# A change to a kernel

A Trainium2 kernel in Tile for eight cores. Each change is traced through the code before it is run; then its result is given, and at the end why.

## The inputs

From the reference program:

~~~python
kernel_name = 'mk_seq_preln_d1_jaxref_r8_60642f'
_drawn_inputs = setup_float32
def setup_float32(seed: int=0):
    np.random.seed(seed)
    _w = jnp.asarray
    def _L0_attn_setup():
        import jax, jax.numpy as jnp
        import numpy as np
        COSINE_SIM_SCALE = 8.0
        LN_EPS = 1e-05
        HEADS = 8
        def _l2norm(t, eps=1e-12):
            return t * jax.lax.rsqrt(jnp.sum(t * t, axis=-1, keepdims=True) + eps)
        key = jax.random.key(0)
        k1, k2, k3 = jax.random.split(key, 3)
        b, n, dim = (2, 256, 128)
        inner = 64
        return {'x': jax.random.normal(k1, (b, n, dim), dtype=jnp.float32), 'ln_w': jnp.ones((dim,), dtype=jnp.float32), 'ln_b': jnp.zeros((dim,), dtype=jnp.float32), 'w_qkv': jax.random.normal(k2, (dim, 3 * inner), dtype=jnp.float32) * 0.02, 'w_out': jax.random.normal(k3, (inner, dim), dtype=jnp.float32) * 0.02}
    _L0_attn_in = _L0_attn_setup()
    def _L0_ffn_setup():
        import jax, jax.numpy as jnp
        import numpy as np
        D, H, O, E, TOPK = (128, 512, 128, 8, 2)
        B, S = (4, 128)
        key = jax.random.key(0)
        ks = jax.random.split(key, 12)
        std = 0.02
        return {'hidden_states': jax.random.normal(ks[0], (B, S, D), dtype=jnp.float32), 'norm_weight': jnp.ones((D,), dtype=jnp.float32), 'router_w': jax.random.normal(ks[1], (E, D), dtype=jnp.float32) * std, 'sw1': jax.random.normal(ks[2], (D, H), dtype=jnp.float32) * (1.0 / np.sqrt(D)), 'sb1': jnp.zeros((H,), dtype=jnp.float32), 'sw2': jax.random.normal(ks[3], (H, O), dtype=jnp.float32) * (1.0 / np.sqrt(H)), 'sb2': jnp.zeros((O,), dtype=jnp.float32), 'ew1': jax.random.normal(ks[4], (E, D, H), dtype=jnp.float32) * (1.0 / np.sqrt(D)), 'eb1': jnp.zeros((E, H), dtype=jnp.float32), 'ew2': jax.random.normal(ks[5], (E, H, O), dtype=jnp.float32) * (1.0 / np.sqrt(H)), 'eb2': jnp.zeros((E, O), dtype=jnp.float32)}
    _L0_ffn_in = _L0_ffn_setup()
    _d = {'L0_attn_x': _L0_attn_in['x'], 'L0_attn_ln_w': _L0_attn_in['ln_w'], 'L0_attn_ln_b': _L0_attn_in['ln_b'], 'L0_attn_w_qkv': _L0_attn_in['w_qkv'], 'L0_attn_w_out': _L0_attn_in['w_out'], 'L0_ffn_norm_weight': _L0_ffn_in['norm_weight'], 'L0_ffn_router_w': _L0_ffn_in['router_w'], 'L0_ffn_sw1': _L0_ffn_in['sw1'], 'L0_ffn_sb1': _L0_ffn_in['sb1'], 'L0_ffn_sw2': _L0_ffn_in['sw2'], 'L0_ffn_sb2': _L0_ffn_in['sb2'], 'L0_ffn_ew1': _L0_ffn_in['ew1'], 'L0_ffn_eb1': _L0_ffn_in['eb1'], 'L0_ffn_ew2': _L0_ffn_in['ew2'], 'L0_ffn_eb2': _L0_ffn_in['eb2']}
    _x0 = _d['L0_attn_x']
    _d['L0_attn_x'] = jax.random.normal(jax.random.fold_in(jax.random.key(0), 1), (32, 256, 128), dtype=_x0.dtype)
    del _x0
    return _d
def setup_float32(seed=0):
    import zlib
    import numpy as np
    out = dict(_drawn_inputs(seed))
    spreads = {'L0_attn_ln_w': (1.0, 0.2),
     'L0_attn_ln_b': (0.0, 0.277),
     'L0_ffn_norm_weight': (1.0, 0.2),
     'L0_ffn_sb1': (0.0, 0.1),
     'L0_ffn_sb2': (0.0, 0.1),
     'L0_ffn_eb1': (0.0, 0.1),
     'L0_ffn_eb2': (0.0, 0.1)}
    factors = {}
    for name, (base, spread) in spreads.items():
        noise = np.random.default_rng([zlib.crc32(name.encode()), seed]).standard_normal(out[name].shape)
        drawn = base * np.exp(spread * noise) if base else spread * noise
        out[name] = jnp.asarray(drawn.astype(out[name].dtype))
    for name, factor in factors.items():
        out[name] = (out[name] * factor).astype(out[name].dtype)
    return out
def setup_inputs():
    return {k: jnp.asarray(v).astype(jnp.bfloat16) for k, v in setup_float32(0).items()}
~~~

## The kernel

This version passes the check below. Parts that the changes do not touch are left out, as marked.

~~~python
from concourse import mybir
import concourse.bass as bass
from concourse.masks import make_identity
ACT = mybir.ActivationFunctionType
ALU = mybir.AluOpType
AX = mybir.AxisListType
F32 = mybir.dt.float32
BF = mybir.dt.bfloat16
LIMIT = 1.5
def input_shard_spec():
    return {"L0_attn_x": (("core_a", "core_b", "hbm"), None, None)}
class Buf:
    def __init__(self, make=None, ring=None):
        self.make, self.ring = make, ring
        self.writers, self.readers = [], []
# ... lines 16 to 29 stand in the diff
            deps.update(b.writers)
        for b in w:
            deps.update(b.readers)
            if not b.writers and b.make is not None:
                o.new.append(b)
        for b in r:
            b.readers.append(o)
        for b in w:
            b.writers.append(o)
        o.deps, o.bufs, o.order = deps, list(r) + list(w), list(order)
        self.ops.append(o)
        return o
    def run(self, t0, floor=None):
        todo, self.ops = self.ops, []
        for k in (floor or {}):
            self.free[k] = max(self.free.get(k, t0), floor[k])
        waiting = list(todo)
        order = []
        while waiting:
            cand = []
            for o in waiting:
                est = t0
                ok = all(d.start is not None for d in o.order)
                if not ok:
                    continue
                for d in o.deps:
# ... lines 56 to 62 stand in the diff
                    if b.ring is None:
                        continue
                    log = self.ring_log.setdefault(b.ring, [])
                    n = self.slots[b.ring]
                    if len(log) >= n:
                        for u in log[-n].writers + log[-n].readers:
                            if u.start is None:
                                ok = False
                                break
                            est = max(est, u.end + 0.2)
                    if not ok:
                        break
                if not ok:
# ... lines 76 to 82 stand in the diff
            assert cand, "plan is stuck"
            first = min(cand, key=lambda c: (c[0][1], c[1].prio))
# ... lines 85 to 95 stand in the diff
            waiting.remove(o)
            order.append(o)
            for b in o.new:
                b.t = b.make()
            fn()
        return max(o.end for o in order)
def kernel(tc, ins, outs):
    nc = tc.nc
    out = outs[0]
    x_d = ins["L0_attn_x"]
# ... lines 106 to 112 stand in the diff
        hp = st.enter_context(tc.sbuf_pool(name="hid", bufs=5))
        fb = st.enter_context(tc.sbuf_pool(name="fall", bufs=2))
        dp = st.enter_context(tc.tile_pool(name="dram", bufs=NB, space=bass.MemoryType.DRAM))
        pools = {"s": (st.enter_context(tc.psum_pool(name="ps_s", bufs=2)), 2),
                 "a": (st.enter_context(tc.psum_pool(name="ps_a", bufs=2)), 2),
                 "h": (st.enter_context(tc.psum_pool(name="ps_h", bufs=3)), 3),
                 "y": (st.enter_context(tc.psum_pool(name="ps_y", bufs=1)), 1)}
        pl = Plan()
        for k, (_, n) in pools.items():
# ... lines 122 to 124 left out
        def sb(shape, dt, nm):
            uid[0] += 1
            nm = f"{nm}_{uid[0]}"
            return Buf(lambda: cp.tile(shape, dt, name=nm))
        def ps(shape, dt, nm, tag):
            pool = pools[tag][0]
            return Buf(lambda: pool.tile(shape, dt, name=nm, tag=tag), ring=tag)
        def mm(cols, n=1, ghz=1.95):
            return n * max(cols / ghz / 1e3, 0.03)
        x_sb = cp.tile([P, NB, 2, D], BF, name="x_sb")
        rowa = cp.tile([2, D], BF, name="rowa")
        rowb = cp.tile([1 + E, D], BF, name="rowb")
        wqkv = cp.tile([D, 192], BF, name="wqkv")
        w1r = cp.tile([D, NE, H], BF, name="w1r")
        w2 = cp.tile([P, NE, 4, D], BF, name="w2")
        wout = cp.tile([P, D], BF, name="wout")
        b1 = cp.tile([1, NE, H], BF, name="b1")
# ... lines 142 to 190 stand in the diff
        onesf = cp.tile([P, 1], F32, name="onesf")
        maskf = cp.tile([P, P], F32, name="maskf")
        sel = cp.tile([E, E, P], BF, name="sel")
        def consts():
            nc.gpsimd.memset(epsc[:, 0:1], EPS * EPS)
            nc.gpsimd.memset(epsc[:, 1:2], 1e-12)
            nc.gpsimd.memset(epsc[:, 2:3], 1e-8 * EPS)
            nc.gpsimd.memset(onesf[:], 1.0)
            nc.gpsimd.tensor_copy(out=id0[:], in_=ident[:, 0:1])
        pl.op([("G", 0.3, consts)], 0, w=[KON], r=[ID])
        qkp, vaug, combp, onp, p16, m16, vh = [], [], [], [], [], [], []
        for i in range(NB):
# ... lines 203 to 209 left out
        ZQ = [Buf() for _ in range(NB)]
        ZO = [Buf() for _ in range(NB)]
        def zero_q(eng, i):
            eng.memset(qkp[i][:], 0.0)
            eng.memset(qkp[i][:, :, 0, :, 8:9], -1.0)
            eng.memset(qkp[i][:, :, 1, :, 8:9], 1.0)
            eng.memset(vaug[i][:, :, :, 8:9], 1.0)
        def zero_o(i):
            nc.gpsimd.memset(onp[i][:], 0.0)
            nc.gpsimd.memset(p16[i][:], 0.0)
            nc.gpsimd.memset(m16[i][:], 0.0)
            nc.gpsimd.memset(vh[i][:, :, 0:1], 1.0)
            nc.gpsimd.memset(combp[i][:], 0.0)
            nc.gpsimd.memset(combp[i][:, :, E:E + 1], 1.0)
        def mask():
# ... lines 225 to 239 stand in the diff
        cTf = cp.tile([P, P], F32, name="cTf")
        rhl = cp.tile([P, 2, E], BF, name="rhl")
        wor = cp.tile([P, 2, E], BF, name="wor")
        woT = cp.tile([P, P], BF, name="woT")
        w1 = cp.tile([D, NE, 4, P], BF, name="w1")
        LN, NR, CT, CTF, RHL, WOR, WOT = (Buf() for _ in range(7))
        W1 = [Buf() for _ in range(NE)]
        v = ps([P, 2], BF, "lnps", "a")
# ... lines 248 to 257 stand in the diff
        def split_pos(src, dst):
# ... lines 259 to 277 stand in the diff
                nc.tensor.matmul(v.t[:], cT[:], w1r[:, e, :], start=True, stop=True)
            pl.op([("T", 0.45, go)], prio, r=[CT, W1R[e]], w=[v])
            Z = Buf()
            def src():
                return v.t[:].rearrange("d (p c) -> d c p", c=4)
            pl.op([("A", 0.48, lambda: nc.scalar.copy(w1[:, e, :, :], src()))], prio, r=[v], w=[Z])
            pl.op([("G", 0.6, lambda: nc.gpsimd.tensor_copy(out=w1[0:1, e, :, :], in_=b1[:, e, :].rearrange("o (p c) -> o c p", c=4)))],
                  prio, r=[Z, W1R[e]], w=[W1[e]])
        ssa = cp.tile([P, NB, 32], F32, name="ssa")
        rka = cp.tile([P, NB, 32], F32, name="rka")
        every = cp.tile([P, NB + 1, 8, 2 * D], BF, name="every")
        QK = [Buf() for _ in range(NB)]
        VA = [Buf() for _ in range(NB)]
        RK = [Buf() for _ in range(NB)]
        XRT = [sb([P, 256], BF, "xrT") for _ in range(NB)]
        def attn1(b, pr):
# ... lines 294 to 296 left out
            S6 = [Buf(), Buf()]
            for t in range(2):
                pl.op([("D", 0.2, lambda t=t: nc.vector.bn_stats(st6[:, t, :], x_sb[:, b, t, :]))], pr, r=[X[b]], w=[S6[t]], lat=0.13)
# ... lines 300 to 302 left out
            pl.op([("A", 0.19, lambda: nc.scalar.activation(LNV.t[:], mv.t[:, :, 1], ACT.Ln, bias=epsc[:, 0:1], scale=1.0 + EPS))],
                  pr, r=[mv, KON], w=[LNV])
            pl.op([("A", 0.1, lambda: nc.scalar.activation(rs1.t[:], LNV.t[:], ACT.Exp, scale=-0.5))], pr, r=[LNV], w=[rs1])
            XN = [Buf(), Buf()]
            xn.writers = []
            for t in range(2):
                def go(eng, t=t):
                    eng.tensor_scalar(xn.t[:, t, :], x_sb[:, b, t, :], mv.t[:, t, 0:1], rs1.t[:, t:t + 1], ALU.subtract, ALU.mult)
                pl.op([("D", 0.22, lambda go=go: go(nc.vector)), ("G", 0.76, lambda go=go: go(nc.gpsimd))], pr, r=[rs1], w=[xn])
            tag = "a" if b < 2 else "s"
            xps = ps([P, 2, P], BF, "xT_ps", tag)
            def tr():
                for t in range(2):
                    nc.tensor.transpose(xps.t[:, t, :], xn.t[:, t, :], ident[:])
            pl.op([("T", 0.22, tr)], pr, r=[xn, ID], w=[xps])
            pl.op([("A", 0.45, lambda: nc.scalar.activation(xT.t[:], xps.t[:], ACT.Identity, bias=lncol[:, 1:2], scale=lncol[:, 0:1])),
                   ("D", 0.32, lambda: nc.vector.tensor_scalar(xT.t[:], xps.t[:], lncol[:, 0:1], lncol[:, 1:2], ALU.mult, ALU.add))],
                  pr, r=[xps, LN], w=[xT])
            qps = ps([P, 2, 192], F32, "qkv_ps", tag)
            def proj():
                for t in range(2):
                    nc.tensor.matmul(qps.t[:, t, :], xT.t[:, t, :], wqkv[:], start=True, stop=True)
            pl.op([("T", 0.32, proj)], pr, r=[xT, WQ], w=[qps])
            pl.op([("A", 0.26, lambda: nc.scalar.activation(sq.t[:], qps.t[:, :, 0:128], ACT.Square))], pr, r=[qps], w=[sq])
            pl.op([("D", 0.34, lambda: nc.vector.tensor_reduce(ssa[:, b, :], sq.t[:].rearrange("p t (g d) -> p (t g) d", d=8),
                                                              AX.X, ALU.add))], pr, r=[sq], w=[RK[b]])
            SS = Buf()
            SS.writers = list(RK[b].writers)
            LK = sb([P, 32], F32, "lk")
            pl.op([("A", 0.21, lambda: nc.scalar.activation(LK.t[:], ssa[:, b, :], ACT.Ln, bias=epsc[:, 1:2]))], pr, r=[SS, KON], w=[LK])
            pl.op([("A", 0.12, lambda: nc.scalar.activation(rka[:, b, :], LK.t[:], ACT.Exp, scale=-0.5))], pr, r=[LK], w=[RK[b]])
            pl.op([("A", 0.16, lambda: nc.scalar.copy(vaug[b][:, :, :, 0:8], qps.t[:, :, 128:192].rearrange("p t (h d) -> p t h d", d=8)))],
                  pr + 0.5, r=[qps, ZQ[b]], w=[VA[b]])
            for t in range(2):
                pl.op([("D", 0.2, lambda t=t: nc.vector.tensor_tensor(
                    qkp[b][:, t, :, :, 0:8].rearrange("p q h d -> p (q h) d"),
                    qps.t[:, t, 0:128].rearrange("p (g d) -> p g d", d=8),
                    rka[:, b, t * 16:(t + 1) * 16].unsqueeze(2).to_broadcast([P, 16, 8]), ALU.mult))], pr, r=[qps, RK[b], ZQ[b]], w=[QK[b]])
        def rawx(b, pr):
            v = ps([P, 2, P], BF, "xr_ps", "h")
            def tr():
                for t in range(2):
                    nc.tensor.transpose(v.t[:, t, :], x_sb[:, b, t, :], ident[:])
            pl.op([("T", 0.22, tr)], pr, r=[X[b], ID], w=[v])
            pl.op([("A", 0.27, lambda: nc.scalar.copy(XRT[b].t[:], v.t[:].rearrange("p t f -> p (t f)"))),
                   ("D", 0.2, lambda: nc.vector.tensor_copy(out=XRT[b].t[:], in_=v.t[:].rearrange("p t f -> p (t f)")))],
                  pr, r=[v], w=[XRT[b]])
        def qk_transposes(b, dst):
            for g in range(2):
                for q in range(2):
# ... lines 353 to 360 stand in the diff
                nc.vector.tensor_copy(out=qT[:], in_=qT_ps[:])
                for t in range(2):
                    for r in range(4):
                        sm = pools["s"][0].tile([P, 2, 256], F32, name="sm", tag="s")
                        for g in range(2):
                            nc.tensor.matmul(sm[:, g, 0:128 * (t + 1)], qT[32 * r:32 * r + 32, 0, g, t * 128:(t + 1) * 128],
                                             qT[32 * r:32 * r + 32, 1, g, 0:128 * (t + 1)],
                                             start=True, stop=True, tile_position=(32 * r, 0))
                        sx = fb.tile([P, 2, 256], F32, name="sx")
                        if t:
                            nc.vector.tensor_copy(out=sx[:, :, 0:128], in_=sm[:, :, 0:128])
                        nc.vector.tensor_tensor(sx[:, :, t * 128:(t + 1) * 128], sm[:, :, t * 128:(t + 1) * 128],
                                                maskf[:].unsqueeze(1).to_broadcast([P, 2, 128]), ALU.add)
                        m = fb.tile([P, 2], F32, name="mx")
# ... lines 375 to 404 stand in the diff
            pT0 = cp.tile([P, 4, 2, 256], BF, name=f"pT0_{b}")
            pT1 = cp.tile([P, 4, 2, 128], BF, name=f"pT1_{b}")
            P0, P1 = [Buf(), Buf()], [Buf(), Buf()]
            M0, M1 = [Buf(), Buf()], [Buf(), Buf()]
            for r in range(4):
                v = ps([P, 2, 256], F32, "s0", "s")
                def sc(r=r, v=v):
                    for g in range(2):
                        nc.tensor.matmul(v.t[:, g, :], qT.t[32 * r:32 * r + 32, 1, g, 0:128], qT.t[32 * r:32 * r + 32, 0, g, :],
                                         start=True, stop=True, tile_position=(32 * r, 0))
                pl.op([("T", 0.35, sc)], pr, r=[qT], w=[v])
                pl.op([("A", 0.48, lambda r=r, v=v: nc.scalar.activation(pT0[:, r, :, :], v.t[:], ACT.Exp, scale=8.0))], pr, r=[v], w=[P0[r // 2]])
                if r % 2:
# ... lines 418 to 420 left out
                    pl.op([("G", 0.58, am)], pr, r=[P0[r // 2]], w=[M0[r // 2]])
            for r in range(4):
# ... lines 423 to 427 left out
                pl.op([("T", 0.25, sc1)], pr, r=[qT], w=[v])
                pl.op([("A", 0.26, lambda r=r, v=v: nc.scalar.activation(pT1[:, r, :, :], v.t[:], ACT.Exp, scale=8.0))], pr, r=[v], w=[P1[r // 2]])
                if r % 2:
# ... lines 431 to 433 left out
                    pl.op([("G", 0.58, am1)], pr, r=[P1[r // 2]], w=[M1[r // 2]])
# ... lines 435 to 442 left out
            pl.op([("T", 0.75, av)], pr, r=M0 + M1 + [VA[b]], w=[ops_])
            rec = sb([P, 2, 8], F32, "rec")
            ON, oT = Buf(), sb([P, 2, P], BF, "oT")
            pl.op([("D", 0.17, lambda: nc.vector.reciprocal(rec.t[:], ops_.t[:, :, :, 8]))], pr, r=[ops_], w=[rec])
            pl.op([("D", 0.2, lambda: nc.vector.tensor_tensor(
                onp[b][:, :, 0:64].rearrange("p t (h d) -> p t h d", d=8), ops_.t[:, :, :, 0:8],
                rec.t[:].unsqueeze(3).to_broadcast([P, 2, 8, 8]), ALU.mult))], pr, r=[ops_, rec, ZO[b]], w=[ON])
            tps = ps([P, 2, P], BF, "oT_ps", "a")
            def tr():
                for t in range(2):
                    nc.tensor.transpose(tps.t[:, t, :], onp[b][:, t, :], ident[:])
            pl.op([("T", 0.2, tr)], pr, r=[ON, ID], w=[tps])
            pl.op([("D", 0.2, lambda: nc.vector.tensor_copy(out=oT.t[:], in_=tps.t[:])),
                   ("A", 0.27, lambda: nc.scalar.copy(oT.t[:], tps.t[:]))], pr, r=[tps], w=[oT])
            prj = ps([P, 2, D], F32, "pr", "a")
            def proj():
                for t in range(2):
                    nc.tensor.matmul(prj.t[:, t, :], oT.t[:, t, :], wout[:], start=True, stop=True)
# ... lines 461 to 463 left out
            pl.op([("D", 0.34, lambda: nc.vector.tensor_tensor(x1.t[:], prj.t[:], x_sb[:, b, :, :], ALU.add))], pr, r=[prj, X[b]], w=[x1])
# ... lines 465 to 475 left out
            for t in range(2):
                pl.op([("D", 0.2, lambda t=t: nc.vector.bn_stats(st6[:, t, :], x1.t[:, t, :]))], pr, r=[x1], w=[S6[t]], lat=0.13)
# ... lines 478 to 480 left out
            pl.op([("A", 0.19, lambda: nc.scalar.activation(ln2.t[:], mv.t[:, :, 1], ACT.Ln, bias=epsc[:, 2:3], scale=1.0 + 1e-8))],
                  pr, r=[mv, KON], w=[ln2], lat=0.13)
            pl.op([("A", 0.1, lambda: nc.scalar.activation(rs2.t[:], ln2.t[:], ACT.Exp, scale=-0.5))], pr, r=[ln2], w=[rs2])
            VH = Buf()
            for t in range(2):
                pl.op([("D", 0.26, lambda t=t: nc.vector.tensor_scalar(vh[b][:, t, 1:D], x1.t[:, t, 1:D], mv.t[:, t, 0:1], rs2.t[:, t:t + 1],
                                                                      ALU.subtract, ALU.mult))], pr, r=[x1, mv, rs2, ZO[b]], w=[VH])
# ... lines 488 to 490 left out
            def trv():
                for t in range(2):
                    nc.tensor.transpose(vps.t[:, t, :], vh[b][:, t, :], ident[:])
            pl.op([("T", 0.2, trv)], pr, r=[VH, ID], w=[vps])
            pl.op([("D", 0.2, lambda: nc.vector.tensor_copy(out=vT.t[:], in_=vps.t[:].rearrange("p t f -> p (t f)"))),
                   ("A", 0.27, lambda: nc.scalar.copy(vT.t[:], vps.t[:].rearrange("p t f -> p (t f)")))], pr, r=[vps], w=[vT])
            ex, ex1, p = sb([P, 2, E], F32, "ex"), sb([P, 2, E], F32, "ex1"), p16[b]
            for t in range(2):
                pl.op([("A", 0.08, lambda t=t: nc.scalar.activation(ex.t[:, t, :], lg.t[:, t, :], ACT.Exp, scale=rs2.t[:, t:t + 1]))],
                      pr, r=[lg, rs2], w=[ex])
            PV, top, M2, rest, den, den1, se, CB = Buf(), sb([P, 2, 8], F32, "top"), Buf(), sb([P, 2, 16], F32, "rest"), \
                sb([P, 2], F32, "den"), sb([P, 2], F32, "den1"), sb([P, 2, E], F32, "se"), Buf()
            pl.op([("D", 0.08, lambda: nc.vector.tensor_scalar(ex1.t[:], ex.t[:], 1.0, None, ALU.add))], pr, r=[ex], w=[ex1], lat=0.13)
            pl.op([("D", 0.17, lambda: nc.vector.reciprocal(p[:, :, 0:E], ex1.t[:]))], pr, r=[ex1, ZO[b]], w=[PV], lat=0.13)
            for t in range(2):
                pl.op([("D", 0.08, lambda t=t: nc.vector.max(top.t[:, t, :], p[:, t, 0:E]))], pr, r=[PV], w=[top], lat=0.13)
            pl.op([("D", 0.07, lambda: nc.vector.tensor_copy(out=m16[b][:, :, 0:2], in_=top.t[:, :, 0:2]))], pr, r=[top], w=[M2], lat=0.13)
            pl.op([("D", 0.07, lambda: nc.vector.scalar_tensor_tensor(den.t[:], top.t[:, :, 0], 1e-6, top.t[:, :, 1], ALU.add, ALU.add))],
                  pr, r=[top], w=[den], lat=0.13)
            for t in range(2):
                pl.op([("D", 0.09, lambda t=t: nc.vector.match_replace(rest.t[:, t, :], m16[b][:, t, :], p[:, t, :], 0.0))],
                      pr, r=[M2, PV], w=[rest], lat=0.13)
            pl.op([("D", 0.08, lambda: nc.vector.reciprocal(den1.t[:], den.t[:]))], pr, r=[den], w=[den1], lat=0.13)
            pl.op([("D", 0.09, lambda: nc.vector.tensor_tensor(se.t[:], p[:, :, 0:E], rest.t[:, :, 0:E], ALU.subtract))],
                  pr, r=[rest, PV], w=[se], lat=0.13)
            pl.op([("D", 0.09, lambda: nc.vector.tensor_tensor(combp[b][:, :, 0:E], se.t[:], den1.t[:].unsqueeze(2).to_broadcast([P, 2, E]),
                                                              ALU.mult))], pr, r=[se, den1, ZO[b]], w=[CB])
            cps = ps([P, 2, P], BF, "cT_ps", "a")
            def trc():
                for t in range(2):
                    nc.tensor.transpose(cps.t[:, t, :], combp[b][:, t, :], ident[:])
            pl.op([("T", 0.2, trc)], pr, r=[CB, ID], w=[cps])
            combT = sb([P, 256], BF, "combT")
            s["combT"] = combT
            pl.op([("D", 0.2, lambda: nc.vector.tensor_copy(out=combT.t[:], in_=cps.t[:].rearrange("p t f -> p (t f)"))),
                   ("A", 0.27, lambda: nc.scalar.copy(combT.t[:], cps.t[:].rearrange("p t f -> p (t f)")))], pr, r=[cps], w=[combT])
            xe = cp.tile([P, E, 256], BF, name=f"xe_{b}")
            XE = [Buf() for _ in range(E // 2)]
            s["xe"], s["XE"] = xe, XE
            if b == 0:
                for i in range(E // 2):
                    v = ps([P, 2, 256], F32, "cb_ps", "h")
# ... lines 533 to 545 stand in the diff
                def mul(eng, i=i):
                    eng.tensor_tensor(xe[:, 2 * i:2 * i + 2, :], CBT.t[:, 2 * i:2 * i + 2, :],
                                      vT.t[:].unsqueeze(1).to_broadcast([P, 2, 256]), ALU.mult)
                pl.op([("D", 0.35, lambda mul=mul: mul(nc.vector)), ("G", 1.12, lambda mul=mul: mul(nc.gpsimd))], pr, r=[CBT, vT], w=[XE[i]])
        chain = []
        def ffn(b, t0, nt, slot, pr):
            s = S[b]
            ntok = nt * 128
            per = 512 // ntok
            lo = t0 * 128
            y = ps([P, nt, D], F32, "y", "y")
            steps = [(e, c) for e in range(NE) for c in range(0, 4, per)]
            pend = []
            firstop = []
            def layer2(n, h):
                e, c = steps[n]
                def go():
                    for k in range(per):
                        for t in range(nt):
                            nc.tensor.matmul(y.t[:, t, :], h.t[:, k, t * 128:(t + 1) * 128], w2[:, e, c + k, :],
                                             start=(n == 0 and k == 0 and t == 0), stop=False, skip_group_check=True)
                o = pl.op([("T", mm(128, 4), go)], pr + 0.1 + 0.01 * n, r=[h, W2S], w=[y], after=firstop)
                if not firstop:
                    firstop.append(o)
            for n, (e, c) in enumerate(steps):
                hps = ps([P, per, ntok], F32, "hps", "h")
                h = Buf(lambda: hp.tile([P, per, ntok], BF, name="h", tag="h"), ring="hid")
# ... lines 573 to 577 left out
                chain[:] = [pl.op([("T", mm(512), l1)], pr + 0.01 * n, r=[src, W1[e]], w=[hps], order=chain)]
                pl.op([("A", 0.48, lambda h=h, hps=hps: nc.scalar.activation(h.t[:], hps.t[:], ACT.Relu)),
                       ("D", 0.6, lambda h=h, hps=hps: nc.vector.tensor_scalar(h.t[:], hps.t[:], 0.0, None, ALU.max))],
# ... lines 581 to 586 left out
            def bias():
                for t in range(nt):
                    nc.tensor.matmul(y.t[:, t, :], s["combT"].t[:, lo + t * 128:lo + (t + 1) * 128], b2[:], start=False, stop=True,
                                     skip_group_check=True)
            pl.op([("T", mm(128, nt), bias)], pr + 0.3, r=[s["combT"], B2], w=[y], after=list(y.writers))
            mine = sb([P, nt, D], BF, "mine")
            pl.op([("D", 0.07 + 0.135 * nt, lambda: nc.vector.tensor_tensor(mine.t[:], y.t[:], s["x1"].t[:, t0:t0 + nt, :], ALU.add))],
                  pr - 50, r=[y, s["x1"]], w=[mine])
            GOT = Buf()
            dst = every[:, slot, :, 0:nt * D]
            pl.op([("G", 0.2, lambda: box["cc"].remote_dma_broadcast_einops(
                dst, mine.t[:].rearrange("p t d -> p (t d)"), remote_sem=box["cc"].sems[slot], repeat="R p f -> S p R f"))],
                pr - 50, r=[mine], w=[GOT], lat=4.0)
            pl.op([("G", 0.05, lambda: box["cc"].wait_inc(box["cc"].sems[slot], 16, acquire=[dst]))], 1000 + slot, r=[GOT], w=[GOT],
                  after=GOT.writers)
            for t in range(nt):
# ... lines 603 to 628 stand in the diff
        ffn(NB - 1, 1, 1, NB, 240)
# ... lines 630 to 634 stand in the diff
~~~

## The check

Each version is built for the chip and then run in the instruction-level simulator with its race detector on. The run must end, and the outputs must be finite and agree with the reference within bounds. A version can fail by a data race, a semaphore race, a deadlock, NaN or inf, wrong values, a read of memory that it has not written, or a refusal by the build. The simulator fills memory that was never written with NaN and refuses most reads of bytes that still belong to an earlier tile. Tile gives a tile its slot at its first write; tiles of one tag take their slots in the order in which the code first writes them, while other ready work may be reordered; a deadlock over slots is found when the kernel is built.

## Change 1, to the kernel above

~~~diff
--- before.py
+++ after.py
@@ -16,14 +16,14 @@
         self.t = None
         self.before = None
 class Op:
-    __slots__ = ("opts", "deps", "bufs", "new", "prio", "lat", "start", "end", "eng", "fn", "order")
+    __slots__ = ("ready", "opts", "deps", "bufs", "new", "prio", "lat", "start", "end", "eng", "fn", "order")
 class Plan:
     def __init__(self):
         self.ops, self.free, self.ring_log, self.dma_free = [], {}, {}, 0.0
         self.slots = {}
     def op(self, opts, prio, r=(), w=(), after=(), lat=0.2, order=()):
         o = Op()
-        o.opts, o.prio, o.lat, o.start = opts, prio, lat, None
+        o.opts, o.prio, o.lat, o.start, o.ready = opts, prio, lat, None, 0.0
         deps = set(after)
         o.new = []
         for b in r:
@@ -56,7 +56,7 @@
                     if d.start is None:
                         ok = False
                         break
-                    est = max(est, d.end + d.lat)
+                    est = max(est, d.end + d.lat, d.ready)
                 if not ok:
                     continue
                 for b in o.new:
@@ -76,7 +76,7 @@
                     continue
                 best = None
                 for eng, dur, fn in o.opts:
-                    s = max(est, self.free.get(eng, t0))
+                    s = max([est] + [self.free.get(e, t0) for e in eng])
                     if best is None or s + dur < best[0] - 1e-9:
                         best = (s + dur, s, eng, dur, fn)
                 cand.append((best, o))
@@ -85,11 +85,12 @@
             (_, s0, e0, d0, _), _ = first
             pick = first
             for c in cand:
-                if c[0][2] == e0 and c[1].prio < pick[1].prio and c[0][1] <= s0 + 0.3 * d0:
+                if set(c[0][2]) & set(e0) and c[1].prio < pick[1].prio and c[0][1] <= s0 + 0.3 * d0:
                     pick = c
             (end, s, eng, dur, fn), o = pick
             o.start, o.end, o.eng, o.fn = s, end, eng, fn
-            self.free[eng] = end
+            for e in eng:
+                self.free[e] = end
             for b in o.new:
                 if b.ring is not None:
                     self.ring_log[b.ring].append(b)
@@ -106,7 +107,6 @@
     P, D, H, E, NB = 128, 128, 512, 8, 4
     NE = E + 1
     EPS = 1e-5
-    NPREP = 9
     import contextlib
     with contextlib.ExitStack() as st:
         cp = st.enter_context(tc.sbuf_pool(name="const", bufs=1))
@@ -142,49 +142,48 @@
         b2 = cp.tile([P, D], BF, name="b2")
         ident = cp.tile([P, P], BF, name="ident")
         X = [Buf() for _ in range(NB)]
-        LNR, WQ, NWR, W1S, W2S, WO, B2, ID, KON, MASK = (Buf() for _ in range(10))
+        LNR, WQ, NWR, W1S, W2S, WO, B2, ID, KON, MASK, SEL = (Buf() for _ in range(11))
         W1R = [Buf() for _ in range(NE)]
-        dma_t = [1.0]
+        dma_t, hw_t = [0.0], [0.7]
         def load(eng, dst, src, us, w):
-            start = max(dma_t[0], 1.0)
+            hw_t[0] += 0.37
+            start = max(dma_t[0], hw_t[0])
             dma_t[0] = start + us
-            issue = 0.4 if eng == "SP" else 0.75
-            e = nc.sync if eng == "SP" else nc.scalar
+            e = nc.sync if eng == "S" else nc.scalar
             def go():
                 e.dma_start(out=dst, in_=src)
-            o = pl.op([(eng, issue, go)], 0, w=w)
-            o.lat = max(1.9, start + us + 1.0 - 0.4 * len(pl.ops))
+            o = pl.op([(eng, 0.37 if eng == "S" else 0.73, go)], 0, w=w)
+            o.ready = start + us + 0.95
             return o
-        pl.op([("A", 0.01, lambda: None)], -1)
-        load("SP", x_sb[:, 0, :, :], x_d[0, :, :].rearrange("(t p) d -> p t d", p=P), 0.37, [X[0]])
+        load("S", x_sb[:, 0, :, :], x_d[0, :, :].rearrange("(t p) d -> p t d", p=P), 0.37, [X[0]])
         load("A", rowa[0:1, :], ins["L0_attn_ln_w"][:].unsqueeze(0), 0.0, [LNR])
         load("A", rowa[1:2, :], ins["L0_attn_ln_b"][:].unsqueeze(0), 0.0, [LNR])
         pl.op([("A", 1.3, lambda: nc.scalar.preload_act_table_set("natural_log_exp_and_others"))], 0)
-        load("SP", x_sb[:, 1, :, :], x_d[1, :, :].rearrange("(t p) d -> p t d", p=P), 0.37, [X[1]])
-        load("SP", wqkv[:], ins["L0_attn_w_qkv"][:, :], 0.27, [WQ])
+        load("S", x_sb[:, 1, :, :], x_d[1, :, :].rearrange("(t p) d -> p t d", p=P), 0.37, [X[1]])
+        load("S", wqkv[:], ins["L0_attn_w_qkv"][:, :], 0.27, [WQ])
         for b in range(2, NB):
-            load("SP", x_sb[:, b, :, :], x_d[b, :, :].rearrange("(t p) d -> p t d", p=P), 0.37, [X[b]])
-        load("SP", rowb[E:E + 1, :], ins["L0_ffn_norm_weight"][:].unsqueeze(0), 0.0, [NWR])
-        load("SP", w1r[:, 0, :], ins["L0_ffn_sw1"][:, :], 0.37, [W1R[0]])
-        load("SP", b1[:, 0, :], ins["L0_ffn_sb1"][:].unsqueeze(0), 0.0, [W1R[0]])
-        load("SP", b1[:, 1:NE, :], ins["L0_ffn_eb1"][:, :].unsqueeze(0), 0.0, W1R[1:])
-        load("SP", rowb[0:E, :], ins["L0_ffn_router_w"][:, :], 0.0, [NWR])
+            load("S", x_sb[:, b, :, :], x_d[b, :, :].rearrange("(t p) d -> p t d", p=P), 0.37, [X[b]])
+        load("S", rowb[E:E + 1, :], ins["L0_ffn_norm_weight"][:].unsqueeze(0), 0.0, [NWR])
+        load("S", w1r[:, 0, :], ins["L0_ffn_sw1"][:, :], 0.37, [W1R[0]])
+        load("S", b1[:, 0, :], ins["L0_ffn_sb1"][:].unsqueeze(0), 0.0, [W1R[0]])
+        load("S", b1[:, 1:NE, :], ins["L0_ffn_eb1"][:, :].unsqueeze(0), 0.0, W1R[1:])
+        load("S", rowb[0:E, :], ins["L0_ffn_router_w"][:, :], 0.0, [NWR])
         for e in range(0, E, 2):
-            load("SP", w1r[:, 1 + e:3 + e, :], ins["L0_ffn_ew1"][e:e + 2, :, :].rearrange("e d h -> d e h"), 0.8, W1R[1 + e:3 + e])
+            load("S", w1r[:, 1 + e:3 + e, :], ins["L0_ffn_ew1"][e:e + 2, :, :].rearrange("e d h -> d e h"), 0.8, W1R[1 + e:3 + e])
         ZW = Buf()
         def zero_pads():
             nc.gpsimd.memset(wout[:], 0.0)
             nc.gpsimd.memset(b2[:], 0.0)
         pl.op([("G", 0.35, lambda: make_identity(nc, ident[:]))], 0, w=[ID])
         pl.op([("G", 0.3, zero_pads)], 0, w=[ZW])
-        o = load("SP", wout[0:64, :], ins["L0_attn_w_out"][:, :], 0.1, [WO])
+        o = load("S", wout[0:64, :], ins["L0_attn_w_out"][:, :], 0.1, [WO])
         o.deps.update(ZW.writers)
-        load("SP", w2[:, 0, :, :], ins["L0_ffn_sw2"][:, :].rearrange("(p c) o -> p c o", c=4), 0.37, [W2S])
+        load("S", w2[:, 0, :, :], ins["L0_ffn_sw2"][:, :].rearrange("(p c) o -> p c o", c=4), 0.37, [W2S])
         for e in range(0, E, 4):
-            load("SP", w2[:, 1 + e:5 + e, :, :], ins["L0_ffn_ew2"][e:e + 4, :, :].rearrange("e (p c) o -> p e c o", c=4), 1.6, [W2S])
-        o = load("SP", b2[0:E, :], ins["L0_ffn_eb2"][:, :], 0.0, [B2])
+            load("S", w2[:, 1 + e:5 + e, :, :], ins["L0_ffn_ew2"][e:e + 4, :, :].rearrange("e (p c) o -> p e c o", c=4), 1.6, [W2S])
+        o = load("S", b2[0:E, :], ins["L0_ffn_eb2"][:, :], 0.0, [B2])
         o.deps.update(ZW.writers)
-        o = load("SP", b2[E:E + 1, :], ins["L0_ffn_sb2"][:].unsqueeze(0), 0.0, [B2])
+        o = load("S", b2[E:E + 1, :], ins["L0_ffn_sb2"][:].unsqueeze(0), 0.0, [B2])
         o.deps.update(ZW.writers)
         epsc = cp.tile([P, 3], F32, name="epsc")
         id0 = cp.tile([P, 1], F32, name="id0")
@@ -225,15 +224,16 @@
             nc.gpsimd.memset(maskf[:], 0.0)
             nc.gpsimd.affine_select(out=maskf[:], in_=maskf[:], pattern=[[-1, P]], compare_op=ALU.is_ge, fill=-1e30, base=0,
                                     channel_multiplier=1)
-            nc.gpsimd.tensor_copy(out=sel[:], in_=ident[0:E, 0:E].unsqueeze(2).to_broadcast([E, E, P]))
         for i in range(NB):
-            if i < 2:
+            if i < 3:
                 pl.op([("D", 0.65, lambda i=i: zero_q(nc.vector, i))], 1, w=[ZQ[i]])
             else:
                 pl.op([("G", 1.1, lambda i=i: zero_q(nc.gpsimd, i))], 1, w=[ZQ[i]])
         for i in range(NB):
-            pl.op([("G", 0.7, lambda i=i: zero_o(i))], 2, w=[ZO[i]])
-        pl.op([("G", 1.5, mask)], 3, w=[MASK], r=[ID])
+            pl.op([("G", 0.75, lambda i=i: zero_o(i))], 22 + 16 * i, w=[ZO[i]])
+        pl.op([("G", 0.5, mask)], 3, w=[MASK])
+        pl.op([("G", 1.0, lambda: nc.gpsimd.tensor_copy(out=sel[:], in_=ident[0:E, 0:E].unsqueeze(2).to_broadcast([E, E, P])))],
+              23, w=[SEL], r=[ID])
         lncol = cp.tile([P, 2], F32, name="lncol")
         nrcol = cp.tile([P, 1 + E], F32, name="nrcol")
         cT = cp.tile([P, P], BF, name="cT")
@@ -248,10 +248,10 @@
         pl.op([("T", 0.1, lambda v=v: nc.tensor.transpose(v.t[:], rowa[:], ident[0:2, 0:2]))], 5, r=[LNR, ID], w=[v])
         pl.op([("D", 0.08, lambda v=v: nc.vector.tensor_copy(out=lncol[:], in_=v.t[:]))], 5, r=[v], w=[LN])
         v = ps([P, 10], BF, "nrps", "h")
-        pl.op([("T", 0.1, lambda v=v: nc.tensor.transpose(v.t[:, 0:1 + E], rowb[:], ident[0:1 + E, 0:1 + E]))], 45, r=[NWR, ID], w=[v])
-        pl.op([("D", 0.08, lambda v=v: nc.vector.tensor_copy(out=nrcol[:], in_=v.t[:, 0:1 + E]))], 45, r=[v], w=[NR])
+        pl.op([("T", 0.1, lambda v=v: nc.tensor.transpose(v.t[:, 0:1 + E], rowb[:], ident[0:1 + E, 0:1 + E]))], 39, r=[NWR, ID], w=[v])
+        pl.op([("D", 0.08, lambda v=v: nc.vector.tensor_copy(out=nrcol[:], in_=v.t[:, 0:1 + E]))], 39, r=[v], w=[NR])
         nwc = nrcol[:, E:E + 1]
-        pl.op([("D", 0.16, lambda: nc.vector.tensor_scalar(cT[:], ident[:], id0[:], nwc, ALU.subtract, ALU.mult))], 45, r=[NR, KON, ID], w=[CT])
+        pl.op([("D", 0.16, lambda: nc.vector.tensor_scalar(cT[:], ident[:], id0[:], nwc, ALU.subtract, ALU.mult))], 39, r=[NR, KON, ID], w=[CT])
         def split(src, dst):
             nc.vector.tensor_scalar(dst[:, 0, :], src[:], -1.0, None, ALU.mult)
             nc.vector.scalar_tensor_tensor(dst[:, 1, :], src[:], -1.0, dst[:, 0, :], ALU.mult, ALU.subtract)
@@ -259,19 +259,19 @@
             nc.vector.tensor_copy(out=dst[:, 0, :], in_=src[:])
             nc.vector.tensor_tensor(dst[:, 1, :], src[:], dst[:, 0, :], ALU.subtract)
         def router():
-            pl.op([("D", 0.2, lambda: nc.vector.tensor_scalar(cTf[:], ident[:], -1.0 / D, nwc, ALU.add, ALU.mult))], 101, r=[NR], w=[CTF])
+            pl.op([("D", 0.2, lambda: nc.vector.tensor_scalar(cTf[:], ident[:], -1.0 / D, nwc, ALU.add, ALU.mult))], 24, r=[NR], w=[CTF])
             v = ps([P, E], F32, "rC_ps", "h")
-            pl.op([("T", 0.3, lambda v=v: nc.tensor.matmul(v.t[:], cTf[:], nrcol[:, 0:E], start=True, stop=True))], 101, r=[CTF], w=[v])
-            pl.op([("D", 0.4, lambda v=v: split(v.t, rhl))], 101, r=[v], w=[RHL])
+            pl.op([("T", 0.3, lambda v=v: nc.tensor.matmul(v.t[:], cTf[:], nrcol[:, 0:E], start=True, stop=True))], 24, r=[CTF], w=[v])
+            pl.op([("D", 0.4, lambda v=v: split(v.t, rhl))], 24, r=[v], w=[RHL])
             v = ps([P, P], BF, "woT_ps", "h")
-            pl.op([("T", 0.1, lambda v=v: nc.tensor.transpose(v.t[:], wout[:], ident[:]))], 101, r=[WO, ID], w=[v])
-            pl.op([("D", 0.15, lambda v=v: nc.vector.tensor_copy(out=woT[:], in_=v.t[:]))], 101, r=[v], w=[WOT])
+            pl.op([("T", 0.1, lambda v=v: nc.tensor.transpose(v.t[:], wout[:], ident[:]))], 24, r=[WO, ID], w=[v])
+            pl.op([("D", 0.15, lambda v=v: nc.vector.tensor_copy(out=woT[:], in_=v.t[:]))], 24, r=[v], w=[WOT])
             v = ps([P, E], F32, "wor_ps", "h")
             def wor_mm(v):
                 nc.tensor.matmul(v.t[:], woT[:], rhl[:, 0, :], start=True, stop=False)
                 nc.tensor.matmul(v.t[:], woT[:], rhl[:, 1, :], start=False, stop=True)
-            pl.op([("T", 0.3, lambda v=v: wor_mm(v))], 101, r=[WOT, RHL], w=[v])
-            pl.op([("D", 0.4, lambda v=v: split_pos(v.t, wor))], 101, r=[v], w=[WOR])
+            pl.op([("T", 0.3, lambda v=v: wor_mm(v))], 24, r=[WOT, RHL], w=[v])
+            pl.op([("D", 0.4, lambda v=v: split_pos(v.t, wor))], 24, r=[v], w=[WOR])
         def prep(e, prio):
             v = ps([P, H], F32, "w1ps", "h")
             def go():
@@ -353,8 +353,8 @@
                     for t in range(2):
                         nc.tensor.transpose(dst[:, q, g, t * 128:(t + 1) * 128],
                                             qkp[b][:, t, q, g * 4:(g + 1) * 4, :].rearrange("p h d -> p (h d)"), ident[:])
-        def row_max():
-            for b in range(NB):
+        def row_max(batches):
+            for b in batches:
                 qT_ps = pools["a"][0].tile([P, 2, 2, 256], BF, name="qTm_ps", tag="a")
                 qk_transposes(b, qT_ps)
                 qT = fb.tile([P, 2, 2, 256], BF, name="qTm")
@@ -375,30 +375,38 @@
                         nc.vector.tensor_reduce(m[:], sx[:, :, 0:128 * (t + 1)], AX.X, ALU.max)
                         for g in range(2):
                             nc.vector.tensor_scalar(qkp[b][:, t, 0, 4 * g + r, 8:9], m[:, g:g + 1], -1.0, -1.0, ALU.mult, ALU.add)
-        flag = cp.tile([1, 1], mybir.dt.int32, name="flag")
-        def check(pr):
-            okc = cp.tile([P, NB], F32, name="okc")
+        def check(batches, pr):
+            n, b0 = len(batches), batches[0]
+            okc, ok1 = cp.tile([P, n], F32, name=f"okc{b0}"), cp.tile([P, n], F32, name=f"ok1{b0}")
+            flag = cp.tile([1, 1], mybir.dt.int32, name=f"flag{b0}")
             OK, OK1, FL = Buf(), Buf(), Buf()
-            for b in range(NB):
+            def either(dur, go):
+                return [("D", dur, lambda: go(nc.vector)), ("G", dur + 0.11, lambda: go(nc.gpsimd))]
+            for i, b in enumerate(batches):
                 n2, n3 = sb([P, 32], F32, "n2"), sb([P, 32], F32, "n3")
-                pl.op([("G", 0.15, lambda b=b, n2=n2: nc.gpsimd.tensor_tensor(n2.t[:], ssa[:, b, :], rka[:, b, :], ALU.mult))], pr, r=[RK[b]], w=[n2])
-                pl.op([("G", 0.15, lambda b=b, n2=n2, n3=n3: nc.gpsimd.tensor_tensor(n3.t[:], n2.t[:], rka[:, b, :], ALU.mult))],
+                pl.op(either(0.1, lambda e, b=b, n2=n2: e.tensor_tensor(n2.t[:], ssa[:, b, :], rka[:, b, :], ALU.mult)), pr, r=[RK[b]], w=[n2])
+                pl.op(either(0.1, lambda e, b=b, n2=n2, n3=n3: e.tensor_tensor(n3.t[:], n2.t[:], rka[:, b, :], ALU.mult)),
                       pr, r=[RK[b], n2], w=[n3])
-                pl.op([("D", 0.1, lambda b=b, n3=n3: nc.vector.tensor_reduce(okc[:, b:b + 1], n3.t[:], AX.X, ALU.max))], pr, r=[n3], w=[OK], lat=0.13)
-            ok1 = cp.tile([P, NB], F32, name="ok1")
+                pl.op([("D", 0.1, lambda i=i, n3=n3: nc.vector.tensor_reduce(okc[:, i:i + 1], n3.t[:], AX.X, ALU.max))], pr, r=[n3], w=[OK], lat=0.13)
             pl.op([("D", 0.07, lambda: nc.vector.tensor_scalar(ok1[:], okc[:], LIMIT, None, ALU.is_le))], pr, r=[OK], w=[OK1])
             v = ps([1, 1], F32, "cnt_ps", "h")
             def count():
-                for b in range(NB):
-                    nc.tensor.matmul(v.t[:], ok1[:, b:b + 1], onesf[:], start=(b == 0), stop=(b == NB - 1))
-            pl.op([("T", 0.2, count)], pr, r=[OK1], w=[v])
-            return pl.op([("D", 0.08, lambda: nc.vector.tensor_copy(out=flag[:], in_=v.t[:]))], pr, r=[v], w=[FL])
+                for i in range(n):
+                    nc.tensor.matmul(v.t[:], ok1[:, i:i + 1], onesf[:], start=(i == 0), stop=(i == n - 1))
+            pl.op([("T", 0.06 * n, count)], pr, r=[OK1, KON], w=[v])
+            pl.op([("D", 0.08, lambda: nc.vector.tensor_copy(out=flag[:], in_=v.t[:]))], pr, r=[v], w=[FL], lat=0.1)
+            def branch():
+                ok = nc.values_load(flag[0:1, 0:1], engines=[mybir.EngineType.PE, mybir.EngineType.DVE], min_val=0, max_val=n * P)
+                with tc.If(ok < n * P):
+                    row_max(batches)
+            pl.op([("TD", 1.1, branch)], pr, r=[FL, MASK, ID] + [QK[b] for b in batches], w=[SAFE[b] for b in batches])
+        SAFE = [Buf() for _ in range(NB)]
         S = [dict() for _ in range(NB)]
         def attn2(b, pr):
             s = S[b]
             qps = ps([P, 2, 2, 256], BF, "qT_ps", "a")
             qT = sb([P, 2, 2, 256], BF, "qT")
-            pl.op([("T", 0.75, lambda: qk_transposes(b, qps.t))], pr, r=[QK[b], ID], w=[qps])
+            pl.op([("T", 0.6, lambda: qk_transposes(b, qps.t))], pr, r=[QK[b], SAFE[b], ID], w=[qps])
             for q in range(2):
                 pl.op([("D", 0.33, lambda q=q: nc.vector.tensor_copy(out=qT.t[:, q, :, :], in_=qps.t[:, q, :, :])),
                        ("A", 0.48, lambda q=q: nc.scalar.copy(qT.t[:, q, :, :], qps.t[:, q, :, :]))], pr, r=[qps], w=[qT])
@@ -533,13 +541,13 @@
                     def bc(i=i, v=v):
                         for k in range(2):
                             nc.tensor.matmul(v.t[:, k, :], sel[:, 2 * i + k, :], combT.t[0:E, :], start=True, stop=True)
-                    pl.op([("T", 0.3, bc)], pr, r=[combT, MASK], w=[v])
+                    pl.op([("T", 0.3, bc)], pr, r=[combT, SEL], w=[v])
                     pl.op([("D", 0.6, lambda i=i, v=v: nc.vector.tensor_tensor(
                         xe[:, 2 * i:2 * i + 2, :], v.t[:], vT.t[:].unsqueeze(1).to_broadcast([P, 2, 256]), ALU.mult))], pr, r=[v, vT], w=[XE[i]])
                 return
             CD, CBT = Buf(lambda: dp.tile([E, 256], BF, name="cd")), sb([P, E, 256], BF, "cB")
-            pl.op([("SP", 0.4, lambda: nc.sync.dma_start(out=CD.t[:, :], in_=combT.t[0:E, :]))], pr, r=[combT], w=[CD], lat=2.0)
-            pl.op([("SP", 0.4, lambda: nc.sync.dma_start(out=CBT.t[:].rearrange("p e f -> p (e f)"),
+            pl.op([("S", 0.4, lambda: nc.sync.dma_start(out=CD.t[:, :], in_=combT.t[0:E, :]))], pr, r=[combT], w=[CD], lat=2.0)
+            pl.op([("S", 0.4, lambda: nc.sync.dma_start(out=CBT.t[:].rearrange("p e f -> p (e f)"),
                                                         in_=CD.t[:, :].rearrange("e f -> (e f)").partition_broadcast(P)))],
                   pr, r=[CD], w=[CBT], lat=3.6)
             for i in range(E // 2):
@@ -603,26 +611,18 @@
                 def store(t=t):
                     nc.sync.dma_start(out=out[:, :, :].rearrange("(r b) (t p) d -> b t p r d", b=NB, p=P)[b, t0 + t, :, :, :],
                                       in_=every[:, slot, :, t * D:(t + 1) * D])
-                pl.op([("SP", 0.4, store)], 1000, r=[GOT])
+                pl.op([("S", 0.4, store)], 1000, r=[GOT])
         box = {}
         for b in range(NB):
-            attn1(b, 10 + 5 * b)
-            rawx(b, 55 + b)
-        for e in range(NPREP):
-            prep(e, 50 + e)
-        fl = check(30)
-        with tc.manual_schedule():
-            t = pl.run(0.0)
-        ok = nc.values_load(flag[0:1, 0:1], engines=[mybir.EngineType.PE, mybir.EngineType.DVE], min_val=0, max_val=NB * P)
-        with tc.If(ok < NB * P):
-            row_max()
-        print("block 1", fl.end, {k: round(v, 2) for k, v in pl.free.items()})
-        tb = max(fl.end + 1.0, pl.free["T"], pl.free["D"])
+            attn1(b, 10 if b == 0 else 30 + b)
+            rawx(b, 25 if b == 0 else 40 + b)
+        check([0], 12)
+        check([1, 2, 3], 35)
         router()
-        for e in range(NPREP, NE):
-            prep(e, 105 + 0.1 * e)
+        for e in range(NE):
+            prep(e, 40 + 0.1 * e)
         for b in range(NB):
-            attn2(b, 100 + 10 * b)
+            attn2(b, 20 if b == 0 else 100 + 10 * b)
         for b in range(NB - 1):
             ffn(b, 0, 2, b, 200 + 10 * b)
         ffn(NB - 1, 0, 1, NB - 1, 230)
@@ -630,5 +630,5 @@
         with tc.collective(replica_groups=[list(range(8))], shared_outs=[every[:]], sems=NB + 1) as cc:
             box["cc"] = cc
             with tc.manual_schedule():
-                t = pl.run(0.0, {"T": tb, "D": tb})
-        print("block 2", t)
+                t = pl.run(0.0)
+        print("plan", t)
~~~

### Trace

1. The diff, in order.
- `Op` gains `ready`, and `est` takes `d.ready`. `eng` becomes a string of one-letter engines, so "TD" occupies T and D, and "SP" becomes "S".
- `NPREP` goes. `load` gets a new time model; destinations and sources stay.
- `sel` is filled by its own op under `SEL`. `zero_q` runs on D for i < 3. `zero_o` gets later priorities.
- Router and nrps priorities change.
- `row_max(batches)` and `check(batches, pr)` become per group, with `okc{b0}`, `ok1{b0}`, `flag{b0}`. The `tc.If` moves into a planned op `branch` that writes `SAFE`.
- `attn2` transposes read `SAFE[b]`, and `bc` reads `SEL`.
- The two blocks become one `pl.run(0.0)` inside `tc.collective` and `tc.manual_schedule`.

2. Engine strings. `max([est] + [self.free.get(e, t0) for e in eng])` works for "T", "D", "TD" and "S". A missed "SP" in a left-out line would iterate "S" and "P", which shifts the plan's times. The order emitted still obeys `deps`.

3. Is `sel` written before its first read? The new op has `w=[SEL], r=[ID]`, and `bc` has `r=[combT, SEL]`. `maskf` keeps `MASK`, which the branch reads. Both are closed by those lists.

4. Zeroing. `onp`, `vh` and `combp` writes list `ZO[b]`, and so does the write of `PV`. The `m16` copy reads `top`, which reads `PV`. So every partial write to a padded tile comes after its memset, even with `zero_o(3)` at priority 70.

5. Loads. `wout` and `b2` still take `ZW.writers` into their deps. `count` now reads `KON`, which the writer of `onesf` holds. The `id0` reader lists `KON` too. No unwritten byte appears here.

6. `check` values. For [0], n = 1: `okc` is [128,1], one matmul with start and stop, `flag` is 128 when all is well, and the test is `ok < 128`. For [1,2,3], n = 3: columns 0..2, start at i = 0, stop at i = 2, limit 384. `rka[:, b, :]` and `ssa[:, b, :]` use the batch while `okc` uses i, which is consistent. The elementwise operands are in SBUF, so G is legal for them. The lambdas bind `b`, `n2`, `n3` and `i`.

7. Data order around the branch. It reads `QK[b]` and writes `SAFE[b]`. `qk_transposes` in `attn2` reads `SAFE[b]`, so the rewritten `qkp[b][:, t, 0, ..., 8:9]` is emitted before it is used. K rows are not touched. No reader of `qkp` gets stale program order.

8. Slots. `row_max` takes `pools["a"][0].tile(... "qTm_ps")` and `pools["s"][0].tile(... "sm")`. These are direct tiles, not `Buf` objects. The branch op has only `SAFE` in `w`, with no `make` and no ring. The plan's slot test loops over `o.new`, so it never asks whether an "a" or "s" slot is free when the branch is emitted. Before the change, the `If` stood after the whole first run, when every `attn1` tile had seen its last reader. The question is which "a" and "s" tiles are live where the branch now falls.

9. Tags: `tag = "a" if b < 2 else "s"`. Both `xT_ps` and `qkv_ps` of batches 2 and 3 use "s", which has 2 slots. `qkv_ps` lives from `proj` until the two DVE multiplies into `qkp`, passing Square, reduce, Ln and Exp on the way. The ring order is xT(2), xT(3), qkv(2), qkv(3). Each qkv replaces a dead xT, so both slots can hold a qkv tile together.

10. Times for batch 0 by the plan's own numbers. `hw_t` gives x0 a start of 1.07 and ready 2.39. bn_stats ends at 2.79, and Ln and Exp end near 3.7. xn ends near 4.35, transposes near 4.75, xT near 5.3, proj at 5.8. Square ends near 6.3, reduce near 6.8, Ln near 7.2, Exp near 7.55. The multiplies run to about 8.15. The check goes n2, n3, reduce, ok1, count, flag at roughly 0.3 each, finishing near 9.4. The branch is ready near 9.5, at priority 12.

11. Times for batches 2 and 3. x2 is ready at 4.24 and x3 at 4.61. Batch 2: bn_stats near 4.7, xn near 6.3, xT near 7.2, proj near 7.7, Square 8.2, reduce 8.7, Exp 9.4, multiplies from about 9.6. Batch 3 is a few tenths later: proj near 8, multiplies near 10. DVE also serves batches 0 and 1 and the check at better priority, so both sets of multiplies move later rather than earlier. The short bn_aggr step is left out, so the figures are approximate.

12. At about 9.5, both projections have been emitted and both sets of multiplies probably have not. The branch has priority 12 against 32 and 33, so a near tie goes to the branch. The emitted order is then: proj(2), proj(3), branch, multiplies(2), multiplies(3). Inside the `If`, the first `sm` write on PE needs an "s" slot. Both belong to qkv tiles whose last readers are DVE instructions after the `If`. DVE also runs the `If`, where it must read `sm`, so it cannot reach them. This is a cycle: PE waits for the release, and DVE waits for PE. A false condition at run time does not help, because slots are assigned when the kernel is built and the `manual_schedule` order is fixed.

13. Does "a" have the same trouble at this branch? `qT_ps(0)` waits for `SAFE[0]`, so it is not live. Batch 1 holds at most one of xT and qkv, and qkv(0) ends with its multiplies and the `vaug` copy. One "a" slot is probably free. The trouble sits on "s".

14. The second branch, priority 35, comes after all `QK`, while `attn2(0)` at priority 20 fills `s0` tiles in "s" and others in "a". The plan again reserves nothing for it. Here `exp` on A usually follows each score closely, so a slot may be free, but no line ensures it.

15. Space. The new tiles are a few bytes per partition. PSUM stays at 2+2+3+1 = 8 banks. Bank sharing inside the `If` goes through tiles, so no unordered access arises.

16. Weighing. Data order, masks, flags and operands close. What stays open is the unplanned need for "s" and "a" slots inside a branch placed among live tiles. By the estimated times, both "s" slots are held by tiles whose readers follow the branch. The forecast is a slot deadlock found at build. The remaining chance of a pass rests on where the exact plan places the branch.

Verdict before the run: it deadlocks (chance of passing: 24 in 100).

### Result

The version deadlocked.

~~~text
concourse.bass_interp.DeadlockException: Deadlock detected!
Tile sm_444 (needed by I-432, BassTileConditionalBlock from kernel.py::400) is waiting for a slot of tag 's' of pool 'ps_s' (bufs=2); only 1 of that tag's slots is held (by qkv_ps_399), but this control-flow block can't start until as many are free as its body uses.
If the tiles on a line above must be live at the same time, raise bufs= for their tag or give some of them another tag.
Core 0, ins I-526, InstTensorCopy from kernel.py::268 deadlocked waiting for instruction I-432, BassTileConditionalBlock from kernel.py::400 to start in instruction I-526
Core 0, ins I-528, InstMatmult from kernel.py::278 deadlocked waiting for instruction I-432, BassTileConditionalBlock from kernel.py::400 to start in instruction I-528
Core 0, ins I-529, InstTensorReduce from kernel.py::327 deadlocked waiting for instruction I-526, InstTensorCopy from kernel.py::268 to start in instruction I-529
Core 0, ins I-533, InstMatmult from kernel.py::354 deadlocked waiting for instruction I-451, InstTensorScalarPtr from kernel.py::377 to complete in instruction I-533
Core 0, ins I-533, InstMatmult from kernel.py::354 deadlocked waiting for instruction I-478, InstTensorScalarPtr from kernel.py::377 to complete in instruction I-533
Core 0, ins I-533, InstMatmult from kernel.py::354 deadlocked waiting for instruction I-434, InstMatmult from kernel.py::354 to start in instruction I-533
Core 0, ins I-533, InstMatmult from kernel.py::354 deadlocked waiting for instruction I-528, InstMatmult from kernel.py::278 to start in instruction I-533
Core 0, ins I-534, InstMatmult from kernel.py::354 deadlocked waiting for 
~~~

## Trying a fix

Steps 8 and 12 found it: `I-432`, the `tc.If` of line 400, precedes the reduce `I-529` that reads `qkv_ps_399`. One held slot of `ps_s` suffices, not two, since `sm` needs both. The branch op must reserve its `s` and `a` slots, and `run` must count repeated rings.

~~~diff
--- before.py
+++ after.py
@@ -64,5 +64,5 @@
                         continue
                     log = self.ring_log.setdefault(b.ring, [])
-                    n = self.slots[b.ring]
+                    n = self.slots[b.ring] - sum(c.ring == b.ring for c in o.new[:o.new.index(b)])
                     if len(log) >= n:
                         for u in log[-n].writers + log[-n].readers:
@@ -400,5 +400,6 @@
                 with tc.If(ok < n * P):
                     row_max(batches)
-            pl.op([("TD", 1.1, branch)], pr, r=[FL, MASK, ID] + [QK[b] for b in batches], w=[SAFE[b] for b in batches])
+            hold = [Buf(lambda: None, ring=k) for k in ["s"] * 2 + ["a"] * min(n, 2)]
+            pl.op([("TD", 1.1, branch)], pr, r=[FL, MASK, ID] + [QK[b] for b in batches], w=[SAFE[b] for b in batches] + hold)
         SAFE = [Buf() for _ in range(NB)]
         S = [dict() for _ in range(NB)]
~~~

Each branch is now emitted only after every planned user of the last two `s` tiles, and of the last one or two `a` tiles. Two placeholders of one ring test `log[-2]` and `log[-1]`, so none tests itself. They are taken together and create no PSUM tile, so no holding cycle arises. The new order may expose another fault in the merged schedule, such as one around the conditional inside the collective; that is the main remaining risk. Chance of passing: 77 in 100.

The patched version passed the check.

The run confirms that reserving slots for the branches removes the deadlock; the patched version was not run on a chip. It cures the fault for the check and keeps both checks in the one plan; a branch may stand later. False in the cause: `I-529` "reads `qkv_ps_399`"; that reduce reads `sq`. False in the forecast: "the last one"; with one `a` placeholder only `log[-2]` is tested. Neither hunk was tested alone.

## Why change 1 failed

The error message gives the deciding rule: a control-flow block cannot start until as many slots are free as its body uses. `row_max` makes 2 × 4 = 8 `sm` tiles per batch, so its body needs both "s" slots. Some reader of the held tile must stand behind the block in the fixed order. By the code, its DVE readers are the multiplies into `qkp`. Before the change, the `If` followed the whole first `pl.run`.

On a chip. The build stops while the instructions are being ordered, so no program exists and nothing reaches a chip.

The trace in hindsight. Steps 8 and 12 decided it: direct tiles outside `o.new`, and readers placed after the branch. False in step 12: "Both belong to qkv tiles"; only 1 slot is held. The emitted order given there is false with it: proj(2) and proj(3) before the branch and both sets of multiplies after it would leave two qkv tiles held. Also false there is the picture of PE waiting inside the `If` at the first `sm` write: the block needs both slots before it may start, so PE never enters it. Step 16 repeats that both "s" slots are held. Step 9's ring order was an estimate, and the times in steps 10 and 11 rest partly on the left-out bn_aggr; their load times 2.39, 4.24 and 4.61 recount correctly. Step 14 was right that the plan reserves nothing for the second branch, but one free slot would not be enough: three batches use both slots of "s" and both of "a". That doubt was not run separately; the patched version reserves two of each there.

To carry over. When a Tile `If` is moved among live tiles under a fixed schedule, count the slots per tag that the tiles made in its whole body use, and check that they are all free there, with no use of a tile that holds one of them placed after the block.
